# A change to a kernel

A Trainium2 kernel in raw Bass. Each change is traced through the code before it is run; then its result is given, and at the end why.

## The inputs

From the reference program:

~~~python
kernel_name = 'mk_conv_preact_d4_conv_nchw2048_r4_1588b6'
~~~

The reference program's inputs, by name, type and shape:

~~~text
x: float32 [4, 512, 16, 32]
L0_conv_gate_w: float32 [8, 512]
L0_conv_w1: float32 [8, 1024, 512]
L0_conv_w2: float32 [8, 512, 1024]
L0_conv_w3: float32 [8, 1024, 512]
L1_conv_w3: float32 [512, 1, 3]
L1_conv_w7: float32 [512, 1, 7]
L1_conv_w15: float32 [512, 1, 15]
L1_conv_w_mix: float32 [32, 96]
L2_conv_w3: float32 [512, 1, 3]
L2_conv_w7: float32 [512, 1, 7]
L2_conv_w15: float32 [512, 1, 15]
L2_conv_w_mix: float32 [32, 96]
L3_conv_w3: float32 [512, 1, 3]
L3_conv_w7: float32 [512, 1, 7]
L3_conv_w15: float32 [512, 1, 15]
L3_conv_w_mix: float32 [32, 96]
~~~

## The kernel

This version passes the check below. Parts that the changes do not touch are left out, as marked.

~~~python
import concourse.bass as bass
from concourse import mybir
from contextlib import ExitStack
from dataclasses import dataclass
P = 128
BATCH, SEQ, D, F, E = 4, 512, 512, 1024, 8
QUARTERS = SEQ // P
TILES = BATCH * QUARTERS
TOKENS = BATCH * SEQ
TOP_K = 2
KD = D // P
KF = F // P
# ... lines 13 to 15 left out
GROUP_LANES = GROUP // QUARTERS
# ... lines 17 to 22 left out
LAYERS, HEADS, HD = 3, 16, 32
SCALES = (3, 7, 15)
GROUPS = D // HD
COLS = SEQ
SPAN = GROUP_LANES
SPANS = COLS // SPAN
GROUP_SIZE = GROUP * D
PAIR = 2
LEAD = 4
SCALE_AT = (0, (SCALES[0] + 8) * HD, (SCALES[0] + SCALES[1] + 16) * HD)
LAGS = (sum(SCALES) + 8 * len(SCALES)) * HD
CHUNKS_PER_LAYER = GROUPS * HD // P
CHUNKS = 2 * (E - 1)
FILTERS_FREE = 128
ROW_OF_FILTERS = CHUNKS * P // HD * 2 * LAGS + (QUARTERS - 1) * HD
def windows(s):
    return (SCALES[s] + 1) // QUARTERS + 1
# ... lines 40 to 69 left out
HALVES = 6
def same_batches(pair, other):
    return pair is None or other is None or pair == other
# ... lines 73 to 76 left out
    j, pair = PIECES[i]
# ... lines 78 to 93 left out
SHARES = ((1, 0), (2, 0), (1, 1), (2, 1), (4, None), (5, None), (7, None), (3, None), (6, None), (0, None))
SHARE_OF = {(t, pair): max(i for i, (tile, part) in enumerate(SHARES) if tile == t and same_batches(part, pair))
            for t in range(GROUPS // 2) for pair in (0, 1, None)}
def share_first(i):
    tile, pair = SHARES[i]
    return next(n for n, (h, part) in enumerate(LAYER_ORDER) if head_tile(h) == tile and same_batches(part, pair))
def single_free(n):
    _, h, pair = TASKS[n]
    return max((m + 1 for m, (_, head, part) in enumerate(TASKS[:n])
                if SINGLE_SLOT[head] == SINGLE_SLOT[h] and same_batches(part, pair)), default=None)
def slot_free(l, i):
    tile, pair = SHARES[i]
    first = l * LAYER_TASKS + share_first(i)
    return max((n + 1 for n, (_, h, part) in enumerate(TASKS[:first])
                if TILE_SLOT[head_tile(h)] == TILE_SLOT[tile] and same_batches(part, pair)), default=None)
BANKS = 5
SCALED = 2
SQUARES = 6
SQUARE_AT = {**{h: h - 10 for h in range(11, 16)}, **{h: h - 6 for h in range(6, 11)}, **{h: h for h in range(5)}, 5: 0}
REDUCTIONS = ((8, range(11, 16), None), (12, range(6, 11), None), (15, range(0, 3), None),
              (17, range(3, 5), 0), (18, range(5, 6), 0), (20, range(3, 5), 1), (21, range(5, 6), 1))
PARTS = len(REDUCTIONS)
# ... lines 116 to 122 stand in the diff
         (6, 1): (19,), (6, 2): (20, 21)}
STORES = ((9, 11, 16, range(BATCH)), (13, 6, 11, range(BATCH)), (19, 0, 6, range(PAIR)),
          (19, 0, 3, range(PAIR, BATCH)), (22, 3, 6, range(PAIR, BATCH)))
def build(nc, x, gate_wT, w13T, w2T, taps, mixT, out):
    f32, f32r, i32, u32 = mybir.dt.float32, mybir.dt.float32r, mybir.dt.int32, mybir.dt.uint32
    ALU, ACT, AX = mybir.AluOpType, mybir.ActivationFunctionType, mybir.AxisListType
    acc = nc.dram_tensor("acc", [TOKENS + P, D], f32).ap()
    filters = nc.dram_tensor("filters", [QUARTERS, HD, ROW_OF_FILTERS], f32).ap()
    with ExitStack() as ctx:
        def sb(name, shape, dt=f32):
            return ctx.enter_context(nc.sbuf_tensor(name, shape, dt))
        def sem(name):
            return ctx.enter_context(nc.semaphore(name))
        ident = sb("ident", [P, P])
        group_mean = sb("group_mean", [P, P])
        whole = sb("whole", [P, P])
        y_row = sb("y_row", [P, D])
        to_row = sb("to_row", [P, 1 + COLUMNS], i32)
        put = sb("put", [P, 1], i32)
        row_value = sb("row_value", [P, 1 + COLUMNS])
        table = sb("table", [1, E + PAIR], i32)
        lasting = Lasting(ident, group_mean, whole, y_row, to_row, put, row_value, table, sem("filters_out"), sem("down_done"), sem("w13_ok"), sem("w2_ok"), sem("added"), sem("sp_passed"), sem("pair_end_ok"))
# ... lines 145 to 148 left out
class Lasting:
    ident: object
    group_mean: object
# ... lines 152 to 169 left out
def experts_part(nc, block, lasting_ctx, x, gate_wT, w13T, w2T, acc, taps, mixT, filters, lasting):
    f32, f32r, i32, u32 = mybir.dt.float32, mybir.dt.float32r, mybir.dt.int32, mybir.dt.uint32
    ALU, ACT, AX = mybir.AluOpType, mybir.ActivationFunctionType, mybir.AxisListType
    ident, group_mean, y_row, to_row, put, row_value, table = (
        lasting.ident, lasting.group_mean, lasting.y_row, lasting.to_row, lasting.put, lasting.row_value, lasting.table)
    filters_out, down_done, w13_ok, w2_ok, added, sp_passed = (
        lasting.filters_out, lasting.down_done, lasting.w13_ok, lasting.w2_ok, lasting.added, lasting.sp_passed)
    x_rows = x.rearrange("b (p q) h w -> b p q (h w)", q=QUARTERS)
    normal = nc.dram_tensor("normal", [TOKENS, D], f32).ap()
    normal_rows = normal.rearrange("(b p q) n -> b p q n", b=BATCH, q=QUARTERS)
    with ExitStack() as ctx:
# ... lines 181 to 189 left out
        rows = sb("rows", [P, TILES, D])
        w13_raw = sb("w13_raw", [P, KD, 2, F])
        w2_raw = sb("w2_raw", [P, KF, D])
        w2_hi = sb("w2_hi", [P, KF, D], f32r)
        w2_lo = sb("w2_lo", [P, KF, D], f32r)
# ... lines 195 to 197 left out
        block_row = sb("block_row", [P, D])
# ... lines 199 to 202 left out
        gate_sb = sb("gate_sb", [P, KD, HD])
# ... lines 204 to 210 left out
        mix_sb = late_rows[:, mix_at:mix_at + CHUNKS * 3 * HD].rearrange("p (c s d) -> p c s d", c=CHUNKS, s=3)
# ... lines 212 to 222 left out
        bn = sb("bn", [P, BATCH, QUARTERS, 6])
# ... lines 224 to 246 left out
        pair_over = sb("pair_over", [1, PAIR, TILES])
        pair_end = sb("pair_end", [1, PAIR])
# ... lines 249 to 264 left out
        stat_ps = sem("stat_ps")
# ... lines 266 to 311 left out
        def by_group(q):
            return filters[q, :, q * HD:q * HD + CHUNKS * P // HD * 2 * LAGS].rearrange("r (a n) -> r a n", n=2 * LAGS)
        def columns_of(half):
            return slice(half * F // 2, (half + 1) * F // 2)
        def chunks_of(half):
            return slice(half * HALF, (half + 1) * HALF)
        def pairs_of(quarter):
            return slice(quarter * KF // W2_UNITS, (quarter + 1) * KF // W2_UNITS)
# ... lines 320 to 322 left out
        def load_w2(eng, e, half):
            k = slice(half * KF // 2, (half + 1) * KF // 2)
# ... lines 325 to 338 left out
        def _(sp):
            for b in range(BATCH):
                sp.dma_start(rows[:, b * QUARTERS:(b + 1) * QUARTERS, 0:D], x_rows[b]).then_inc(x_in[b], 16)
            for k in range(KD):
                load_w13(sp, 0, k)
            for b in range(BATCH):
                sp.wait_ge(normed, b + 1)
                sp.dma_start(normal_rows[b], rows[:, b * QUARTERS:(b + 1) * QUARTERS, 0:D]).then_inc(normal_out, 16)
# ... lines 347 to 353 left out
            with sp.Fori(1, E) as e:
# ... lines 355 to 363 left out
                for i in range(2):
                    wait_apart(sp, filter_ok, e * 2 + (i - 1), sp_passed)
                    for q in range(QUARTERS):
                        sp.dma_start(by_group(q)[:, bass.ds(e * 8 + (4 * i - 8), P // HD)],
                                     filter_sb[:, i].rearrange("p s n -> p (s n)")).then_inc(filters_out, 16)
        @block.gpsimd
        def _(pool):
# ... lines 371 to 379 left out
            step(nc.gpsimd.memset(group_mean[:, :], 1.0 / GROUP_LANES))
            blocks = group_mean[:, :].rearrange("p (a c) -> p a c", c=GROUP_LANES)
# ... lines 382 to 395 left out
            step(nc.gpsimd.iota(ids[:, :].rearrange("p (b q) -> p b q", q=QUARTERS),
                                pattern=[[SEQ, BATCH], [1, QUARTERS]], base=1, channel_multiplier=QUARTERS,
# ... lines 398 to 413 left out
            def fetch_rows(g):
                at = slice(g, g + 1) if isinstance(g, int) else bass.ds(g, 1)
# ... lines 416 to 448 left out
        def _(act):
# ... lines 450 to 530 left out
            for i in range(2):
                nc.scalar.activation(filter_sb[:, i, 1].rearrange("p (a d) -> p a d", d=HD),
                                     lasting.whole[:, None, 0:HD].to_broadcast([P, LAGS // HD, HD]), ACT.Copy, scale=0.0).then_inc(filter_zero, 1)
# ... lines 534 to 538 left out
        def _(dve):
# ... lines 540 to 549 left out
            def lane_sums(b, quarters):
                dve.wait_ge(x_in[b], 16)
                for q in quarters:
                    count(nc.vector.bn_stats(bn[:, b, q, :], rows[:, b * QUARTERS + q, 0:D]))
# ... lines 554 to 556 left out
            def deviation(b):
                dve.wait_ge(stat_ps, 2 * b + 1)
                step(nc.vector.tensor_copy(gmv[:, b, :], up_ps[:, 0, 2 * b:2 * b + 2]))
                step(nc.vector.tensor_scalar(dev[:, b, 0:1], mv[:, b, 0:1], gmv[:, b, 0:1], None, ALU.subtract))
                nc.vector.tensor_tensor(dev[:, b, 1:2], dev[:, b, 0:1], dev[:, b, 0:1], ALU.mult).then_inc(centred, 1)
            def variance(b):
                dve.wait_ge(stat_ps, 2 * b + 2)
                nc.vector.tensor_scalar(rstd[:, b, 0:1], up_ps[:, 1, b:b + 1], gmv[:, b, 1:2], EPS, ALU.add, ALU.add).then_inc(rooted, 1)
            def normalise(b):
                dve.wait_ge(rooted, 2 * b + 2)
                step(nc.vector.reciprocal(rstd[:, b, 2:3], rstd[:, b, 1:2]))
                r = rows[:, b * QUARTERS:(b + 1) * QUARTERS, 0:D]
                nc.vector.tensor_scalar(r, r, gmv[:, b, 0:1], rstd[:, b, 2:3], ALU.subtract, ALU.mult).then_inc(normed, 1)
            dve.sem_inc(filters_out, FILTERS_FREE)
            early, late = range(QUARTERS // 2), range(QUARTERS // 2, QUARTERS)
            dve.wait_ge(consts, 1)
            nc.vector.tensor_reduce(pick_expert[:, :], ident[:, :].rearrange("p (k e) -> p e k", k=KD)[:, 0:E, :], axis=AX.X, op=ALU.add).then_inc(pick_expert_ok, 1)
            lane_sums(0, early)
            lane_sums(0, late)
            lane_averages(0)
            lane_sums(1, early)
            deviation(0)
            lane_sums(1, late)
            lane_averages(1)
            for b in range(2, BATCH):
                variance(b - 2)
                lane_sums(b, early)
                deviation(b - 1)
                normalise(b - 2)
                lane_sums(b, late)
# ... lines 587 to 593 left out
            def pick(source, top, which, onehot, t):
# ... lines 595 to 597 left out
                step(nc.vector.tensor_tensor(score[:, t, :], eq[:, t, :], rev[:, None, :].to_broadcast(bc), ALU.mult))
                step(nc.vector.tensor_reduce(best[:, which, t], score[:, t, :], axis=AX.X, op=ALU.max))
                step(nc.vector.tensor_tensor(onehot[:, t], score[:, t, :], best[:, which, t, None].to_broadcast(bc), ALU.is_equal))
            for first_batch, end_batch in ((0, BATCH - 1), (BATCH - 1, BATCH)):
                dve.wait_ge(logits, end_batch)
                t = slice(first_batch * QUARTERS, end_batch * QUARTERS)
                lg = logits_bank(first_batch)[:, 0:TILES * E].rearrange("p (i e) -> p i e", e=E)
                pick(lg, 0, 6, pick1, t)
                step(nc.vector.scalar_tensor_tensor(lg2[:, t, :], pick1[:, t, :], LOW, lg[:, t], ALU.mult, ALU.add))
                pick(lg2, 1, 7, pick2, t)
                nc.vector.tensor_tensor(mask[:, t, :], pick1[:, t, :], pick2[:, t, :], ALU.add).then_inc(mask_ready, 1)
            nc.vector.tensor_tensor(best[:, 2, :], best[:, 1, :], best[:, 0, :], ALU.subtract).then_inc(gap_ready, 1)
            def weigh_picks():
# ... lines 611 to 613 left out
                step(nc.vector.tensor_tensor(pick_weight[:, 1, :], best[:, 3, :], best[:, 5, :], ALU.mult))
                step(nc.vector.tensor_copy(pick_weight[:, 0, :], best[:, 5, :]))
                step(nc.vector.tensor_copy(weight_part[:, 0], pick_weight[:, :, :]))
                count(nc.vector.tensor_tensor(weight_part[:, 1], pick_weight[:, :, :], weight_part[:, 0].bitcast(f32), ALU.subtract))
            dve.wait_ge(ranks, 2)
            step(nc.vector.tensor_copy(totals[:, :, :], hT_ps[:, 4, :].rearrange("p (i e) -> p e i", e=E)))
            step(nc.vector.tensor_tensor_scan(running[:, :, :].rearrange("p e i -> p (e i)"),
                                              restart[:, :, :].rearrange("p e i -> p (e i)"),
                                              totals[:, :, :].rearrange("p e i -> p (e i)"), 0.0, ALU.mult, ALU.add))
# ... lines 623 to 625 left out
            step(nc.vector.tensor_tensor_scan(nblocks[:, 1, :], ones[:, 0:E], nblocks[:, 0, :], 0.0, ALU.mult, ALU.add))
            step(nc.vector.tensor_tensor(nblocks[:, 2, :], nblocks[:, 1, :], nblocks[:, 0, :], ALU.subtract))
            nc.vector.tensor_scalar(table[0:1, 0:E], nblocks[0:1, 1, :], 1.0, None, ALU.subtract).then_inc(table_ready, 1)
            for b in range(PAIR):
                end = (b + 1) * QUARTERS
                count(nc.vector.tensor_scalar(pair_over[0:1, b, :], thresholds[0:1, :], running[0:1, E - 1, end - 1:end], None, ALU.is_lt))
            step(nc.vector.tensor_scalar(nblocks[:, 3, :], nblocks[:, 2, :], float(P), None, ALU.mult))
            step(nc.vector.tensor_tensor(running[:, :, :], running[:, :, :], nblocks[:, 3, :, None].to_broadcast([P, E, TILES]), ALU.add))
            step(nc.vector.tensor_tensor(slot[:, :, :], running[:, :, :].rearrange("p e i -> p i e"),
                                         hT_ps[:, 0, :].rearrange("p (i e) -> p i e", e=E), ALU.subtract))
            step(nc.vector.tensor_tensor(both_slots, slot[:, None, :, :].to_broadcast([P, TOP_K, TILES, E]), both_picks, ALU.mult))
# ... lines 637 to 640 left out
            step(nc.vector.tensor_tensor(slot_base[:, :, :], best[:, 6:8, :], slot_low[:, :, :], ALU.subtract))
            wide = [P, TILES, COLUMNS]
            dve.wait_ge(normal_out, 16 * BATCH)
            for j in range(TOP_K):
# ... lines 645 to 649 left out
                nc.vector.tensor_tensor(id_block[:, j], at_block[:, j], ids[:, :, None].to_broadcast(wide),
                                        ALU.mult).then_inc(id_block_ok, 1)
            def expand_weights():
                flush()
                for j in range(TOP_K):
                    for v in range(PARTS_OF_WEIGHT):
                        nc.vector.tensor_tensor(weight_block[:, j, :, v, :], at_block[:, j],
                                                weight_part[:, v, j, :, None].bitcast(f32).to_broadcast(wide),
                                                ALU.mult).then_inc(weight_block_ok, 1)
# ... lines 659 to 663 left out
            def take_targets():
                step(nc.vector.tensor_scalar(no_row[:, :], row_id[:, :], 0.0, None, ALU.is_equal))
                step(nc.vector.tensor_scalar(no_row[:, :], no_row[:, :], pad_id[:, :], None, ALU.mult))
                count(nc.vector.scalar_tensor_tensor(to_row[:, 1:1 + COLUMNS], row_id[:, :], -1.0, no_row[:, :], ALU.add, ALU.add))
            def take_pair_end():
                step(nc.vector.tensor_reduce(pair_end[0:1, :], pair_over[0:1, :, :], axis=AX.X, op=ALU.add))
                step(nc.vector.tensor_scalar(pair_end[0:1, :], pair_end[0:1, :], nblocks[0:1, 2, E - 1:E], None, ALU.add))
                nc.vector.tensor_scalar(table[0:1, E:E + PAIR], pair_end[0:1, :], 1.0, 16.0, ALU.add, ALU.mult).then_inc(pair_end_ok, 1)
# ... lines 672 to 676 left out
            def split_w13(e, half, chunks=range(KD)):
                for k in chunks:
                    dve.wait_ge(w13_hi_ok, e * W13_UNITS + (half * KD + k + 1))
                    nc.vector.tensor_tensor(w13_lo[:, k, :, columns_of(half)], w13_raw[:, k, :, columns_of(half)],
                                            w13_hi[:, k, :, columns_of(half)].bitcast(f32), ALU.subtract).then_inc(w13_ok, 1)
            def split_w2(e, quarters):
                for q in quarters:
                    dve.wait_ge(w2_hi_ok, e * W2_UNITS + (q + 1))
                    nc.vector.tensor_tensor(w2_lo[:, pairs_of(q)], w2_raw[:, pairs_of(q)], w2_hi[:, pairs_of(q)].bitcast(f32),
                                            ALU.subtract).then_inc(w2_ok, 1)
            def after_first(e, g0):
# ... lines 688 to 692 left out
                for i in range(2):
                    c = bass.ds(e * 2 + (i - 2), 1)
                    tap = 0
                    for s, k in enumerate(SCALES):
                        at = SCALE_AT[s] + (QUARTERS - 1) * HD
                        last = nc.vector.tensor_tensor(
                            filter_sb[:, i, 1, at:at + k * HD].rearrange("p (k d) -> p k d", d=HD),
                            taps_sb[:, c, tap:tap + k].rearrange("p o k -> p (o k)")[:, :, None].to_broadcast([P, k, HD]),
                            mix_sb[:, c, s, :].to_broadcast([P, k, HD]), ALU.mult)
                        tap += k
                    last.then_inc(product_ok, 1)
                for i in range(2):
                    dve.wait_ge(filter_hi_ok, e * 2 + (i - 1))
                    nc.vector.tensor_tensor(filter_sb[:, i, 1].bitcast(f32r), filter_sb[:, i, 1], filter_sb[:, i, 0],
                                            ALU.subtract).then_inc(filter_ok, 1)
            def xT_low(g):
                dve.wait_ge(xT_hi_ok, g + 1)
                nc.vector.tensor_tensor(xT_lo[:, :, :].rearrange("p a n -> p (a n)"), xT_ps[:, :],
                                        xT_hi[:, :, :].rearrange("p a n -> p (a n)").bitcast(f32), ALU.subtract).then_inc(xT_ok, 1)
            def hT_low(g, half):
                dve.wait_ge(hT_hi_ok, 2 * g + (half + 1))
                nc.vector.tensor_tensor(hT_lo[:, chunks_of(half), :], hT_ps[:, chunks_of(half), :],
                                        hT_hi[:, chunks_of(half), :].bitcast(f32), ALU.subtract).then_inc(hT_ok, 1)
            def hide(g, half):
# ... lines 717 to 719 left out
                nc.vector.tensor_tensor(hidden[:, columns_of(half)], silu[:, columns_of(half)], up_ps[:, half, :],
                                        ALU.mult).then_inc(hidden_ok, 1)
# ... lines 722 to 748 left out
        def _(pe):
# ... lines 750 to 755 left out
            def group_means(b):
                pe.wait_ge(averaged, b + 1)
                nc.tensor.matmul(up_ps[:, 0, 2 * b:2 * b + 2], group_mean[:, :], mv[:, b, :], start=True, stop=True).then_inc(stat_ps, 1)
            def group_deviation(b):
                pe.wait_ge(centred, b + 1)
                nc.tensor.matmul(up_ps[:, 1, b:b + 1], group_mean[:, :], dev[:, b, 1:2], start=True, stop=True).then_inc(stat_ps, 1)
            def transpose_batch(b, chunks):
                pe.wait_ge(normed, b + 1)
                for k in chunks:
                    if b:
                        pe.wait_ge(gxT_sb, KD * (b - 1) + k + 1)
                    for q in range(QUARTERS):
                        last = nc.tensor.transpose(gate_banks[k][:, q * P:(q + 1) * P],
                                                   rows[:, b * QUARTERS + q, k * P:(k + 1) * P], ident[:, :])
                    last.then_inc(gxT_ps, 1)
            def gate_product(b, chunks):
                if b and 0 in chunks:
                    pe.wait_ge(logits_T_ok, b)
                for k in chunks:
                    pe.wait_ge(gxT_sb, KD * b + k + 1)
                    last = nc.tensor.matmul(xT_ps[k * HD:(k + 1) * HD, :], gate_sb[:, k, :], gate_xT[:, b % 2, k, :], start=True, stop=True)
                if KD - 1 in chunks:
                    last.then_inc(gate_done, 1)
            def transpose_logits(b):
                pe.wait_ge(logits_T_ok, b + 1)
                pe.wait_ge(pick_expert_ok, 1)
                for q in range(QUARTERS):
                    i = b * QUARTERS + q
# ... lines 784 to 824 left out
            def up_chunk(e, g, half, k):
                pe.wait_ge(w13_ok, e * W13_UNITS + (half * KD + k + 1))
                for a, b in ((xT_hi, w13_hi), (xT_hi, w13_lo), (xT_lo, w13_hi)):
                    for t, o in ((0, gate_ps), (1, up_ps)):
                        last = nc.tensor.matmul(o[:, half, :], a[:, k, :], b[:, k, t, columns_of(half)],
                                                start=(k == 0 and a is xT_hi and b is w13_hi),
                                                stop=(k == KD - 1 and a is xT_lo))
# ... lines 832 to 837 left out
            def down_high(e, g, half):
                pe.wait_ge(hT_hi_ok, 2 * g + (half + 1))
                for k in range(half * HALF, (half + 1) * HALF):
                    if k % 2 == 0:
                        pe.wait_ge(w2_ok, e * W2_UNITS + (k // 2 + 1))
                    for b in (w2_hi, w2_lo):
                        nc.tensor.matmul(y_ps[:, :], hT_hi[:, k, :], b[:, k, :], start=(k == 0 and b is w2_hi), stop=False)
# ... lines 845 to 877 left out
def conv_part(nc, block, lasting_ctx, acc, out, filters, lasting):
    f32, f32r = mybir.dt.float32, mybir.dt.float32r
    ALU, ACT, AX = mybir.AluOpType, mybir.ActivationFunctionType, mybir.AxisListType
    ident, group_mean, whole, filters_out, table = lasting.ident, lasting.group_mean, lasting.whole, lasting.filters_out, lasting.table
    acc_rows = acc[0:TOKENS, :].rearrange("(b p q) n -> b p q n", p=P, q=QUARTERS)
    out_rows = out.rearrange("b (p q) h w -> b p q (h w)", q=QUARTERS)
    phase_rows = filters.rearrange("q r n -> (q r) n")
    begin = (QUARTERS - 1) * HD
    filter_rows = phase_rows[:, begin:begin + CHUNKS * P // HD * 2 * LAGS].rearrange("p (j n) -> p j n", n=LAGS)
    with ExitStack() as ctx:
# ... lines 888 to 893 left out
        split = sb("split", [P, GROUPS, 2, PAIR, LEAD + P, PAIR], f32r)
        stream = sb("stream", [P, GROUPS, COLS])
        rowed = sb("rowed", [P, BATCH, QUARTERS, D])
        ring = sb("ring", [P, RING * 2 * P], f32r)
        shared = sb("shared", [P, SLOTS, 2, PAIR, LEAD + P, PAIR], f32r)
        single = sb("single", [P, SINGLES, PAIR, LEAD + P, PAIR], f32r)
        scaled = [sb(f"scaled{i}", [P, COLS]) for i in range(SCALED)]
        squares = rowed[:, 0:PAIR].rearrange("p b q n -> p (b q) n")[:, 0:SQUARES]
# ... lines 902 to 907 left out
        bn = sb("bn_c", [P, PAIR, QUARTERS, 6])
        lane = sb("lane", [P, PAIR, 2])
        lane_group = sb("lane_group", [P, BATCH, 2])
        lane_dev = sb("lane_dev", [P, PAIR])
        lane_dev2 = sb("lane_dev2", [P, PAIR])
        lane_var = sb("lane_var", [P, PAIR])
        lane_std = sb("lane_std", [P, PAIR])
        lane_rstd = sb("lane_rstd", [P, BATCH])
        stat_ps = ps("stat_ps", [P, 2, 2, SPANS])
# ... lines 917 to 920 left out
        ring_in = [sem(f"ring_in{h}") for h in range(HEADS)]
        shared_ok = sem("shared_ok")
        single_ok = sem("single_ok")
        lane_step = sem("lane_step")
        lane_stat = sem("lane_stat")
        lane_root = sem("lane_root")
        spread = sem("spread")
        first_ok = sem("first_ok")
# ... lines 929 to 944 left out
        def columns(pair):
            return slice(0, COLS) if pair is None else slice(pair * COLS // 2, (pair + 1) * COLS // 2)
        def spans(pair):
            return slice(0, SPANS) if pair is None else slice(pair * SPANS // 2, (pair + 1) * SPANS // 2)
        def batches(pair):
            return range(BATCH) if pair is None else range(PAIR * pair, PAIR * (pair + 1))
        def over_spans(t, pair):
            n = SPANS if pair is None else SPANS // 2
# ... lines 953 to 955 left out
        def split_of(j, part, pair):
            if pair is None:
                return split[:, j, part, :, LEAD:LEAD + P, :].rearrange("p a n c -> p a c n")
            return split[:, j, part, pair, LEAD:LEAD + P, :].rearrange("p n c -> p c n")
        def by_batch(t, pair):
            if pair is None:
                return t.rearrange("p (a c n) -> p a c n", a=PAIR, n=P)
            return t.rearrange("p (c n) -> p c n", n=P)
        def by_token(t, pair):
            if pair is None:
                return t.rearrange("p (a n c) -> p a c n", a=PAIR, n=P)
            return t.rearrange("p (n c) -> p c n", n=P)
        def moving(t, pair, back):
            if pair is None:
# ... lines 970 to 972 left out
        def _(sp):
            def load_rows(b):
                sp.dma_start(rowed[:, b], acc_rows[b]).then_inc(rows_in[b], 16)
            def load_filters(i):
                l, h = HEAD_SEQUENCE[i]
                if RING_AFTER[i] is not None:
# ... lines 979 to 996 left out
            sp.wait_ge(filters_out, FILTERS_FREE + 16 * QUARTERS * CHUNKS)
# ... lines 998 to 1001 left out
            for b in range(PAIR):
# ... lines 1003 to 1006 left out
            sp.wait_ge(rows_in[PAIR - 1], 16)
# ... lines 1008 to 1014 left out
            for tasks, first, end, bs in STORES:
                sp.wait_ge(placed, tasks)
                for b in bs:
                    sp.dma_start(out_rows[b, :, :, first * HD:end * HD], rowed[:, b, :, first * HD:end * HD]).then_inc(stored, 16)
# ... lines 1019 to 1021 left out
        def _(pool):
            def both_parts(t, pair):
                if pair is None:
                    return t[:, :, :, LEAD:LEAD + P, :].rearrange("p v a n c -> p v a (n c)")
                return t[:, :, pair, LEAD:LEAD + P, :].rearrange("p v n c -> p v (n c)")
            def share(l, i):
# ... lines 1028 to 1032 left out
                if slot_free(l, i) is not None:
# ... lines 1034 to 1037 left out
            def tail(n):
# ... lines 1039 to 1043 left out
                if single_free(n) is not None:
# ... lines 1045 to 1060 left out
        def _(act):
            def lane_roots(pair):
                act.wait_ge(lane_step, LANE_STEPS * pair + LANE_VARIANCE)
                nc.scalar.activation(lane_std[:, :], lane_var[:, :], ACT.Sqrt).then_inc(lane_root, 1)
            def take_stream(i):
                j, pair = PIECES[i]
                act.wait_ge(turned, i + 1)
                nc.scalar.activation(stream[:, j, columns(pair)], turn_ps[i % 2][:, columns(pair)], ACT.Copy).then_inc(streamed, 1)
# ... lines 1069 to 1075 left out
            def square(n):
# ... lines 1077 to 1080 left out
                nc.scalar.activation(squares[:, SQUARE_AT[h], columns(pair)], stream[:, h, columns(pair)], ACT.Square).then_inc(squared, 1)
# ... lines 1082 to 1084 left out
            def place(n):
# ... lines 1086 to 1088 left out
                for b in batches(pair):
                    last = nc.scalar.activation(rowed[:, b, :, h * HD:(h + 1) * HD],
                                                turn_ps[k % 2][:, b * P:(b + 1) * P].rearrange("p (q d) -> p q d", d=HD),
                                                ACT.Identity, bias=lane_group[:, b, 0:1])
# ... lines 1093 to 1095 left out
            for i in range(HALVES):
                if i + 1 < HALVES and i != 2:
# ... lines 1098 to 1102 left out
            take_stream(HALVES)
            for i in range(HALVES, len(PIECES)):
                if i + 1 < len(PIECES):
                    take_stream(i + 1)
                high(0, i)
            for l in range(1, LAYERS):
                base = (l - 1) * LAYER_TASKS
                for k in range(TAIL + 3):
                    square(base + k)
                root(l, 0)
                for i in range(2):
                    high(l, i)
                square(base + TAIL + 3)
                high(l, 2)
                square(base + TAIL + 4)
                square(base + TAIL + 5)
                high(l, 3)
                high(l, 4)
                root(l, 1)
                for i in range(5, len(PIECES)):
                    high(l, i)
            for n in range((LAYERS - 1) * LAYER_TASKS, LAYERS * LAYER_TASKS):
                place(n)
        @block.vector
        def _(dve):
            def lane_sums(b):
                dve.wait_ge(rows_in[b], 16)
                for q in range(QUARTERS):
                    nc.vector.bn_stats(bn[:, b % PAIR, q, :], rowed[:, b, q, :]).then_inc(lane_step, 1)
                dve.wait_ge(lane_step, LANE_SUMMED[b] - 1)
                nc.vector.bn_aggr(lane[:, b % PAIR, :], bn[:, b % PAIR, :, :].rearrange("p q s -> p (q s)")).then_inc(lane_step, 1)
            def lane_centre(b):
                n = b % PAIR
                dve.wait_ge(lane_stat, LANE_MEANS[b])
                nc.vector.tensor_copy(lane_group[:, b, :], stat_ps[:, 0, 0, 2 * n:2 * n + 2]).then_inc(lane_step, 1)
                dve.wait_ge(lane_step, LANE_BEGUN[b] + 1)
                nc.vector.tensor_tensor(lane_dev[:, n:n + 1], lane[:, n, 0:1], lane_group[:, b, 0:1], ALU.subtract).then_inc(lane_step, 1)
                dve.wait_ge(lane_step, LANE_BEGUN[b] + 2)
                nc.vector.tensor_tensor(lane_dev2[:, n:n + 1], lane_dev[:, n:n + 1], lane_dev[:, n:n + 1], ALU.mult).then_inc(lane_step, 1)
                if b == 0:
                    dve.wait_ge(filters_out, FILTERS_FREE + 16 * QUARTERS * CHUNKS)
                nc.vector.tensor_scalar(stream[:, :, b * P:(b + 1) * P].rearrange("p j (q d) -> p j q d", d=HD),
                                        rowed[:, b].rearrange("p q (j d) -> p j q d", d=HD),
                                        lane_group[:, b, 0:1], None, ALU.subtract).then_inc(first_ok, 1)
            def lane_scale(pair):
                dve.wait_ge(lane_stat, (PAIR + 1) * (pair + 1))
                nc.vector.scalar_tensor_tensor(lane_var[:, :], stat_ps[:, 1, 0, 0:PAIR], EPS, lane_group[:, PAIR * pair:PAIR * (pair + 1), 1],
                                               ALU.add, ALU.add).then_inc(lane_step, 1)
                dve.wait_ge(lane_root, pair + 1)
                nc.vector.reciprocal(lane_rstd[:, PAIR * pair:PAIR * (pair + 1)], lane_std[:, :]).then_inc(lane_step, 1)
            def take_spread(pair):
                dve.wait_ge(spread, pair + 1)
                nc.vector.tensor_copy(rstd[:, spans(pair)], stat_ps[:, 0, 1, spans(pair)]).then_inc(stat_step, 1)
                dve.wait_ge(stat_step, pair + 1)
            def norm_first(i):
                j, pair = PIECES[i]
                dve.wait_ge(streamed, i + 1)
                if i >= SCALED:
                    dve.wait_ge(high_ok, i - SCALED + 1)
                    dve.wait_ge(low_ok, i - SCALED + 1)
                nc.vector.tensor_tensor(by_span(scaled[i % SCALED][:, columns(pair)]), by_span(stream[:, j, columns(pair)]),
                                        over_spans(rstd, pair), ALU.mult).then_inc(normed, 1)
            def norm(l, i):
                j, pair = PIECES[i]
                n = l * len(PIECES) + i
                x = by_span(stream[:, j, columns(pair)])
                t = by_span(scaled[n % SCALED][:, columns(pair)])
                dve.wait_ge(low_ok, n - SCALED + 1)
                dve.wait_ge(high_ok, n - SCALED + 1)
                nc.vector.tensor_tensor(t, x, over_spans(mean, pair), ALU.subtract).then_inc(centred, 1)
                dve.wait_ge(centred, n - len(PIECES) + 1)
                nc.vector.tensor_tensor(t, t, over_spans(rstd, pair), ALU.mult).then_inc(normed, 1)
            def low(l, i):
# ... lines 1176 to 1180 left out
                nc.vector.tensor_tensor(split_of(j, 1, pair), by_batch(scaled[n % SCALED][:, columns(pair)], pair),
                                        split_of(j, 0, pair).bitcast(f32), ALU.subtract).then_inc(low_ok, 1)
            def add(n):
# ... lines 1184 to 1187 left out
                x = by_batch(stream[:, h, columns(pair)], pair)
                nc.vector.tensor_tensor(x, x, by_token(head_ps[n % BANKS][:, columns(pair)], pair), ALU.add).then_inc(summed, 1)
            def reduce(r, last_task, heads, pair):
# ... lines 1191 to 1194 left out
                nc.vector.tensor_reduce(into[:, 0, spans(pair)],
                                        stream[:, heads.start:heads.stop, columns(pair)].rearrange("p n (g f) -> p g n f", f=SPAN),
                                        axis=AX.XY, op=ALU.add).then_inc(reduced, 1)
                dve.wait_ge(squared, last_task + 1)
                first = SQUARE_AT[heads.start]
                nc.vector.tensor_reduce(into[:, 1, spans(pair)],
                                        squares[:, first:first + len(heads), columns(pair)].rearrange("p n (g f) -> p g n f", f=SPAN),
                                        axis=AX.XY, op=ALU.add).then_inc(reduced, 1)
            def stats_begin(l, pair):
                at = STAT_FIRST + STAT_STEPS * (2 * (l - 1) + pair)
                dve.wait_ge(totalled, PARTS * (l - 1) + PART_END[pair])
                g = spans(pair)
                nc.vector.tensor_copy(mean[:, g], stat_ps[:, 0, 0, g]).then_inc(stat_step, 1)
                dve.wait_ge(stat_step, at + 1)
                nc.vector.tensor_tensor(msq[:, g], mean[:, g], mean[:, g], ALU.mult).then_inc(stat_step, 1)
                dve.wait_ge(stat_step, at + 2)
                nc.vector.tensor_tensor(var[:, g], stat_ps[:, 0, 1, g], msq[:, g], ALU.subtract).then_inc(stat_step, 1)
                dve.wait_ge(stat_step, at + 3)
                nc.vector.tensor_scalar(var[:, g], var[:, g], 0.0, EPS, ALU.max, ALU.add).then_inc(stat_step, 1)
            def stats_end(l, pair):
                at = STAT_FIRST + STAT_STEPS * (2 * (l - 1) + pair)
                dve.wait_ge(rooted, 2 * (l - 1) + pair + 1)
                g = spans(pair)
                nc.vector.reciprocal(rstd[:, g], std[:, g]).then_inc(stat_step, 1)
# ... lines 1219 to 1228 stand in the diff
            norm_first(0)
            for i in range(HALVES):
                if i + 1 < HALVES and i != 2:
                    norm_first(i + 1)
                low(0, i)
                if i == 2:
                    norm_first(i + 1)
                    lane_sums(PAIR)
            lane_sums(PAIR + 1)
            lane_centre(PAIR)
            lane_centre(PAIR + 1)
            lane_scale(1)
            take_spread(1)
            norm_first(HALVES)
            for i in range(HALVES, len(PIECES)):
                if i + 1 < len(PIECES):
                    norm_first(i + 1)
                low(0, i)
                if i in EARLY_AT:
                    for k in EARLY_AT[i]:
                        add(k)
            for l in range(1, LAYERS):
                base = (l - 1) * LAYER_TASKS
                part = PARTS * (l - 1)
                for k in range(EARLY, TAIL):
                    add(base + k)
                    for r, (end, heads, pair) in enumerate(REDUCTIONS):
                        if end == k:
                            reduce(part + r, base + k, heads, pair)
                add(base + TAIL)
                add(base + TAIL + 1)
                reduce(part + 3, base + TAIL + 1, range(3, 5), 0)
                add(base + TAIL + 2)
                reduce(part + 4, base + TAIL + 2, range(5, 6), 0)
                add(base + TAIL + 3)
                stats_begin(l, 0)
                stats_end(l, 0)
                norm(l, 0)
                norm(l, 1)
                low(l, 0)
                add(base + TAIL + 4)
                norm(l, 2)
                low(l, 1)
                reduce(part + 5, base + TAIL + 4, range(3, 5), 1)
                low(l, 2)
                add(base + TAIL + 5)
                reduce(part + 6, base + TAIL + 5, range(5, 6), 1)
                norm(l, 3)
                norm(l, 4)
                low(l, 3)
                stats_begin(l, 1)
                norm(l, 5)
                low(l, 4)
                stats_end(l, 1)
                low(l, 5)
                norm(l, 6)
                for i in range(6, len(PIECES)):
                    if i + 1 < len(PIECES):
                        norm(l, i + 1)
                    low(l, i)
                    if i in EARLY_AT:
                        for k in EARLY_AT[i]:
                            add(base + LAYER_TASKS + k)
            base = (LAYERS - 1) * LAYER_TASKS
            for k in range(EARLY, LAYER_TASKS):
                add(base + k)
        @block.tensor
        def _(pe):
            def lane_means(b):
                pe.wait_ge(lane_step, LANE_SUMMED[b])
                n = b % PAIR
                nc.tensor.matmul(stat_ps[:, 0, 0, 2 * n:2 * n + 2], group_mean[:, :], lane[:, n, :], start=True, stop=True).then_inc(lane_stat, 1)
            def lane_deviations(pair):
                pe.wait_ge(lane_step, LANE_STEPS * pair + LANE_CENTRED)
                nc.tensor.matmul(stat_ps[:, 1, 0, 0:PAIR], group_mean[:, :], lane_dev2[:, :], start=True, stop=True).then_inc(lane_stat, 1)
            def spread_lanes(pair):
                pe.wait_ge(lane_step, LANE_STEPS * (pair + 1))
                for b in batches(pair):
                    at = slice(b * P // SPAN, (b + 1) * P // SPAN)
                    ins = nc.tensor.matmul(stat_ps[:, 0, 1, at], lane_rstd[:, b:b + 1].to_broadcast([P, P]), ident[:, 0:P:SPAN], start=True, stop=True)
                ins.then_inc(spread, 1)
            def turn(i):
                j, pair = PIECES[i]
                if i >= 2:
                    pe.wait_ge(streamed, i - 1)
                pe.wait_ge(first_ok, BATCH if pair is None else PAIR * (pair + 1))
                for b in batches(pair):
                    last = nc.tensor.transpose(turn_ps[i % 2][:, b * P:(b + 1) * P], stream[:, j, b * P:(b + 1) * P], ident[:, :])
                last.then_inc(turned, 1)
            def unturn(n):
                l, h, pair = TASKS[n]
                k = n - (LAYERS - 1) * LAYER_TASKS
                pe.wait_ge(summed, n + 1)
                if k >= 2:
                    pe.wait_ge(placed, k - 1)
                for b in batches(pair):
                    last = nc.tensor.transpose(turn_ps[k % 2][:, b * P:(b + 1) * P], stream[:, h, b * P:(b + 1) * P], ident[:, :])
                last.then_inc(unturned, 1)
            def total(l, part):
                end, heads, pair = REDUCTIONS[part]
                r = PARTS * (l - 1) + part
                pe.wait_ge(reduced, 2 * (r + 1))
                if part == PART_END[0]:
                    pe.wait_ge(stat_step, STAT_FIRST + STAT_STEPS * 2 * (l - 1) + STAT_VARIANCE - 1)
                if part == 0:
                    pe.wait_ge(stat_step, STAT_FIRST + STAT_STEPS * 2 * (l - 1))
                nc.tensor.matmul(stat_ps[:, 0, :, spans(pair)], whole[:, :], partial[r % 2][:, :, spans(pair)],
                                 start=(part == 0), stop=(part == PARTS - 1), skip_group_check=True).then_inc(totalled, 1)
            def head(n):
                l, h, pair = TASKS[n]
                i = HEAD_SEQUENCE.index((l, h))
# ... lines 1340 to 1345 left out
                if pair is None:
                    place = place.rearrange("p (a n) -> p a n", a=PAIR)
# ... lines 1348 to 1362 left out
                        nc.tensor.matmul(place, kernel_hi, x_lo, start=False, stop=False)
                    at += count
                between(n, 3)
                a = head_parts(h)[head_shared(h)[0]][2]
                kernel_hi, kernel_lo = (ring[:, (2 * at + part) * P:(2 * at + part + 1) * P] for part in range(2))
                x_hi, x_lo = (moving(shared[:, TILE_SLOT[head_tile(h)], part], pair, a) for part in range(2))
                pe.wait_ge(shared_ok, 2 * (l * len(SHARES) + SHARE_OF[head_tile(h), pair] + 1))
                nc.tensor.matmul(place, kernel_hi, x_hi, start=False, stop=False)
                nc.tensor.matmul(place, kernel_lo, x_hi, start=False, stop=False)
                nc.tensor.matmul(place, kernel_hi, x_lo, start=False, stop=False)
                at += 1
                a = head_parts(h)[head_single(h)][2]
                kernel_hi, kernel_lo = (ring[:, (2 * at + part) * P:(2 * at + part + 1) * P] for part in range(2))
                x_both = moving(single[:, SINGLE_SLOT[h]], pair, a)
                pe.wait_ge(single_ok, 2 * (n + 1))
                nc.tensor.matmul(place, kernel_hi, x_both, start=False, stop=False)
                last = nc.tensor.matmul(place, kernel_lo, x_both, start=False, stop=True)
                last.then_inc(head_done, 1)
            def between(n, u):
                l, k = divmod(n, LAYER_TASKS)
                if l == 0 and k == 0 and u < 3:
                    turn(2 + u)
                    if u == 2:
                        turn(HALVES - 1)
                if l == 0 and k == 2 and u == 1:
                    lane_means(PAIR)
                    lane_means(PAIR + 1)
                if l == 0 and k == 2 and u == 2:
                    lane_deviations(1)
                if l == 0 and 3 <= k < 7 and u < 3:
                    for i in TURNS[k, u]:
                        turn(i)
                if l < LAYERS - 1:
                    for part, task, unit in ((0, 11, 1), (1, 15, 1), (2, 18, 2), (3, 19, 1), (4, 19, 3)):
                        if (k, u) == (task, unit):
                            total(l + 1, part)
                if l and k == 0 and u >= 2:
                    total(l, 3 + u)
                if l == LAYERS - 1:
                    if u == 1 and k >= 12:
                        unturn(n - 2)
                    elif 7 <= k < 12 and u < 3:
                        unturn(n - k + 2 * (k - 7) + u - 1)
            def first_turns(pair):
                turn(HALVES * pair)
                spread_lanes(pair)
                for i in range(1, 3):
                    turn(HALVES * pair + i)
            lane_means(0)
            lane_means(1)
            lane_deviations(0)
            first_turns(0)
            for l in range(LAYERS):
                for k in range(LAYER_TASKS):
                    head(l * LAYER_TASKS + k)
                    if l == 0 and k == 2:
                        first_turns(1)
            for m in (2, 1):
                unturn(LAYERS * LAYER_TASKS - m)
_OUT = (BATCH, SEQ, 16, 32)
def kernel(**inputs):
    import numpy as np
    import concourse.bacc as bacc
    from concourse.bass_utils import run_bass_kernel_spmd
    a = {k: np.asarray(v) for k, v in inputs.items()}
    w1, w3, w2 = a["L0_conv_w1"], a["L0_conv_w3"], a["L0_conv_w2"]
    w13T = np.stack([w.transpose(0, 2, 1).reshape(E, KD, P, F) for w in (w1, w3)], axis=3)
    w2T = w2.transpose(0, 2, 1).reshape(E, KF, P, D).transpose(0, 2, 1, 3)
    gate_wT = np.zeros((P, KD, HD), np.float32)
    gate_wT[:, :, 0:E] = a["L0_conv_gate_w"].T.reshape(KD, P, E).transpose(1, 0, 2)
    taps = np.zeros((P, CHUNKS, sum(SCALES)), np.float32)
    mixT = np.zeros((P, CHUNKS, len(SCALES), HD), np.float32)
    for l in range(LAYERS):
        mix = a[f"L{l + 1}_conv_w_mix"]
        for j in range(GROUPS):
            c, lanes = l * CHUNKS_PER_LAYER + j // 4, slice(j % 4, P, P // HD)
            for s, k in enumerate(SCALES):
                m = (GROUPS * s + j) % 3
                begin = sum(SCALES[:s])
                taps[lanes, c, begin:begin + k] = a[f"L{l + 1}_conv_w{k}"][j * HD:(j + 1) * HD, 0, ::-1]
                mixT[lanes, c, s, :] = mix[:, m * HD:(m + 1) * HD].T
# ... lines 1444 to 1450 left out
~~~

## The check

Each version is built for the chip and then run in the instruction-level simulator with its race detector on. The run must end, and the outputs must be finite and agree with the reference within bounds. A version can fail by a data race, a semaphore race, a deadlock, NaN or inf, wrong values, a read of memory that it has not written, or a refusal by the build. The simulator fills memory that was never written with NaN and refuses most reads of bytes that still belong to an earlier tile. The race detector takes semaphore waits and drains, with what follows from them, as order. Queue order serves between TensorE's matmuls and transposes, except in the row-tile case below; on another engine it does not order a compute instruction's write after an earlier compute instruction's read, whatever the distance. It also counts as data races, when nothing orders them, two engines on one PSUM bank and 32-partition quadrant, reads included; two matmuls from different row tiles of one tiling mode into one bank and quadrant; and two Pool instructions in which different Q7 cores both read or both write the same 16 partitions, the cores being counted from each operand's start partition. A wait on an engine's compute instruction covers its earlier compute instructions. Most reads of SBUF or PSUM bytes last written under another tensor's name are refused, padding included.

## Change 1, to the kernel above

~~~diff
--- before.py
+++ after.py
@@ -116,7 +116,7 @@
 PART_END = (5, 7)
 SQUARE_AFTER = {h: parts for hs, parts in (((6, 11, 12, 13, 14, 15), 0), ((7, 8, 9, 10), 1), ((0, 1, 2, 3, 4), 2), ((5,), 3))
                 for h in hs}
-LANE_SUMMED, LANE_BEGUN, LANE_MEANS = (5, 13, 23, 28), (5, 13, 28, 31), (1, 2, 5, 5)
+LANE_SUMMED, LANE_BEGUN, LANE_MEANS = (5, 10, 23, 28), (10, 13, 28, 31), (1, 2, 5, 5)
 LANE_CENTRED, LANE_VARIANCE, LANE_STEPS = 16, 17, 18
 STAT_FIRST, STAT_VARIANCE, STAT_STEPS = 2, 4, 5
 TURNS = {(3, 1): (9,), (3, 2): (10, 11), (4, 1): (12, 13), (4, 2): (14, 15), (5, 1): (16,), (5, 2): (17, 18),
@@ -1219,10 +1219,10 @@
                 dve.wait_ge(stat_step, at + STAT_STEPS)
             lane_sums(0)
             nc.vector.memset(split[:, :, :, :, 0:LEAD, :].rearrange("p j v a n c -> p (j v a) (n c)").bitcast(f32), 0.0).then_inc(split_zeroed, 1)
+            lane_sums(1)
             lane_centre(0)
             nc.vector.memset(shared[:, :, :, :, 0:LEAD, :].rearrange("p j v a n c -> p (j v a) (n c)").bitcast(f32), 0.0).then_inc(split_zeroed, 1)
             nc.vector.memset(single[:, :, :, 0:LEAD, :].rearrange("p j a n c -> p (j a) (n c)").bitcast(f32), 0.0).then_inc(split_zeroed, 1)
-            lane_sums(1)
             lane_centre(1)
             lane_scale(0)
             take_spread(0)
~~~

### Trace

1. Hunk 1 sets `LANE_SUMMED[1]` from 13 to 10 and `LANE_BEGUN[0]` from 5 to 10. These are thresholds on semaphore `lane_step`. `LANE_MEANS` keeps (1, 2, 5, 5), on `lane_stat`. Hunk 2 moves DVE `lane_sums(1)` ahead of `lane_centre(0)` and of the `shared` and `single` memsets. It touches `bn`, `lane`, `lane_step`, and indirectly `stat_ps`. No shape changes.

2. Do the new counts on DVE agree? `lane_sums(0)`: four `bn_stats` bring `lane_step` to 4, the wait is 5-1=4, and `bn_aggr` gives 5. The `split` memset increments only `split_zeroed`. `lane_sums(1)`: 6, 7, 8, 9, the wait is 10-1=9, and `bn_aggr` gives 10. `lane_centre(0)`: the copy gives 11 and the wait is 10+1; the subtract gives 12 and the wait is 10+2; the product gives 13. `lane_centre(1)` begins at 13: 14, 15, 16. `LANE_CENTRED` is 16, then `lane_scale(0)` reaches 17 and 18, matching `LANE_VARIANCE` and `LANE_STEPS`. All waits can be met by exactly the intended increments.

3. The second pair starts at 18. `lane_sums(2)` waits 22 and ends at 23, `lane_sums(3)` waits 27 and ends at 28, then centre(2) begins at 28 and centre(3) at 31. Those constants are untouched and still fit.

4. Does anything deadlock? PE order is `lane_means(0)` (wait 5), `lane_means(1)` (wait 10), `lane_deviations(0)` (wait 16). DVE reaches 10 without needing PE, `lane_stat` reaches 1 and 2, and then centre(0) and centre(1) proceed. `lane_sums(1)` needs `rows_in[1]`, a load that the earlier order needed as well. The chain ends, so no cycle appears.

5. Are the SBUF buffers of the two batches disjoint? `bn[:, b % PAIR, ...]` and `lane[:, b % PAIR, :]` use index 0 for batch 0 and 1 for batch 1. `lane_means(0)` reads `lane[:, 0, :]` while DVE writes `lane[:, 1, :]`, so those bytes do not meet. The centre(0) subtraction reads `lane[:, 0, 0:1]`, written at count 5 and covered by the wait at 11.

6. What about `stat_ps`? PE `lane_means(0)` writes `stat_ps[:, 0, 0, 0:2]`, and `lane_means(1)` writes `stat_ps[:, 0, 0, 2:4]`. DVE centre(0) reads `stat_ps[:, 0, 0, 0:2]` with `tensor_copy`. The columns differ, but they are neighbouring fp32 words at the start of one tensor, hence one 2 KiB bank, and both operands span all 128 partitions. The Trainium skill on PSUM (Partial Sum Buffer) states that two engines on the same bank and quadrant collide even at disjoint columns, so the question is whether a wait separates them.

7. In the earlier order, `lane_means(1)` waited for `lane_step` 13. The centre(0) copy was increment 6, so that wait covered the read. Now the PE wait is `pe.wait_ge(lane_step, LANE_SUMMED[1])` = 10, met by the batch 1 `bn_aggr`. The copy is increment 11 and lies beyond it. No edge runs from the copy to the matmul.

8. Is the opposite edge present, matmul(1) before the copy? Centre(0) does `dve.wait_ge(lane_stat, LANE_MEANS[0])` with value 1. `lane_means(0)` supplies that 1 after `lane_step` 5, while DVE is still in the `split` memset or `lane_sums(1)`. The second `.then_inc(lane_stat, 1)`, from `lane_means(1)`, is not required. So once `bn_aggr` finishes at 10, the matmul of batch 1 and the copy of batch 0 are both released, with nothing between them. For the second pair, `LANE_MEANS` 5 makes centre(2) wait for both means, which shows that the missing edge is particular to batch 0.

9. Do other accesses close it indirectly? Centre(0) goes from the `single` memset straight to its `lane_stat` wait and copy; neither memset waits on PE. On PE, `lane_means(1)` follows `lane_means(0)` directly, with only the wait on 10. `lane_deviations(0)` waits for 16 and so is behind both copies. Centre(1) waits `lane_stat` 2 and is ordered after the matmul. Only the centre(0) copy is exposed.

10. Weighing: counts, SBUF bytes and progress all hold. The unordered pair is PE's write to `stat_ps[:, 0, 0, 2:4]` against DVE's read of `stat_ps[:, 0, 0, 0:2]`, in one bank and all quadrants. It is missing on every schedule, whatever time the two memsets add, so a detector that works from waits should report it. The values would likely be right otherwise. The forecast is a PSUM bank data race.

Verdict before the run: it fails with a data race (chance of passing: 4 in 100).

### Result

The version failed with a data race.

~~~text
PsumBankConflict: PSUM bank conflict (core 0): PE WRITE(stat_ps) and the earlier DVE READ(stat_ps) both use PSUM bank 0, partitions 0-31, and nothing orders them: the earlier instruction is DVE instruction #454 and engine PE is only synchronized with DVE instructions through #453.
Prior Instruction I-3495 : DVE TensorCopy wait:S[lane_stat]>=1 out=[dt.float32@lane_group_set:[[8, 128], [1, 2]]] in=[dt.float32@stat_ps_set:[[512, 128], [1, 2]]]  update:S[lane_step]++1
Current Instruction I-4304 :  PE Matmult wait:S[lane_step]>=10 out=[dt.float32@stat_ps_set+2:[[512, 128], [1, 2]]] in=[dt.float32@lane_set+2:[[4, 128], [1, 2]], dt.float32@group_mean_set:[[128, 128], [1, 128]]] start_tensor_calc=True stop_tensor_calc=True tile_size=(128, 128) tile_position=(0, 0)  update:S[lane_stat]++1
~~~

## Trying a fix

Steps 7 and 8 found it: the `TensorCopy` waiting `lane_stat` >= 1 is `lane_centre(0)`, the `Matmult` waiting `lane_step` >= 10 is `lane_means(1)`. A repair can order them; `LANE_MEANS[0]` = 2 does, whereas making PE wait for the copy would delay the early sums' use.

~~~diff
--- before.py
+++ after.py
@@ -117,5 +117,5 @@
 SQUARE_AFTER = {h: parts for hs, parts in (((6, 11, 12, 13, 14, 15), 0), ((7, 8, 9, 10), 1), ((0, 1, 2, 3, 4), 2), ((5,), 3))
                 for h in hs}
-LANE_SUMMED, LANE_BEGUN, LANE_MEANS = (5, 10, 23, 28), (10, 13, 28, 31), (1, 2, 5, 5)
+LANE_SUMMED, LANE_BEGUN, LANE_MEANS = (5, 10, 23, 28), (10, 13, 28, 31), (2, 2, 5, 5)
 LANE_CENTRED, LANE_VARIANCE, LANE_STEPS = 16, 17, 18
 STAT_FIRST, STAT_VARIANCE, STAT_STEPS = 2, 4, 5
~~~

With 2, the copy starts only after both mean matmuls. PE needs `lane_step` 10 for the second, and DVE reaches 10 in `lane_sums(1)` before that wait, so no cycle arises. `lane_deviations(0)` still waits for 16, behind both copies. The second pair already has this form, with 5 in both places. The remaining risk is a further conflict hidden by the first report, for instance in a left-out line; it looks small. Chance of passing: 95 in 100.

The patched version passed the check.

The run confirms that setting `LANE_MEANS[0]` to 2 is enough for the check; the patched version was not run on a chip. It cures the fault: the batch 0 copy now follows both mean matmuls, as in the second pair. It gives up only the freedom of that copy to run before or beside `lane_means(1)`, and keeps the early `lane_sums(1)`. The same wait in `lane_centre(1)` now adds no order. No other printed place needs mending.

## Why change 1 failed

The deciding rule comes from the check as described and from the Trainium skill on PSUM: two engines on one bank and quadrant need an order, even at disjoint columns. Before the change the higher PE threshold also served as that order. The page records status 1004 and wrong read data for overlapping accesses. Both instructions become free around the same `bn_aggr`, so on a chip the two accesses could overlap and collide (not run).

The trace in hindsight. The forecast was right, and by the right cause. Steps 7 and 8 decided it.

Step 9 is false in "Centre(0) goes from the `single` memset straight to its `lane_stat` wait". In the changed code `lane_centre(0)` directly follows `lane_sums(1)`, and the `shared` and `single` memsets come after it. Step 10 repeats the error in "whatever time the two memsets add": they stand behind the copy and delay nothing before it.

The other counts recompute: 5, 10, 13, 16, 17, 18, then 23, 28 and 31; the patched version leaves them as they are. The result confirms what step 6 inferred about the bank: a row stride of 512 fp32 is one 2 KiB bank.

To carry over. When a producer step on one engine is moved ahead of a PSUM read and the count that another engine waits for is lowered to match, check whether the old threshold also covered that read, counting by bank and quadrant rather than by columns.
